# A change to a kernel

A Trainium2 kernel in raw Bass. Each change is traced through the code before it is run; then its result is given, and at the end why.

## The inputs

The reference program's inputs, by name, type and shape:

~~~text
L0_attn_x: float32 [4, 512, 128]
L0_attn_ln_g: float32 [128]
L0_attn_ln_b: float32 [128]
L0_attn_mh_g: float32 [8, 64]
L0_attn_mh_b: float32 [8, 64]
L0_attn_W_up_l: float32 [256, 128]
L0_attn_b_up_l: float32 [256]
L0_attn_W_up_r: float32 [512, 128]
L0_attn_b_up_r: float32 [512]
L0_attn_W_down: float32 [128, 512]
L0_attn_b_down: float32 [128]
L0_attn_conv_w: float32 [4]
L0_attn_conv_b: float32 []
L0_attn_W_skip: float32 [512, 256]
L0_attn_b_skip: float32 [512]
L0_attn_W_i: float32 [8, 256]
L0_attn_b_i: float32 [8]
L0_attn_W_f: float32 [8, 256]
L0_attn_b_f: float32 [8]
L0_attn_W_o: float32 [512, 256]
L0_attn_b_o: float32 [512]
L0_attn_W_q: float32 [512, 256]
L0_attn_b_q: float32 [512]
L0_attn_W_k: float32 [512, 256]
L0_attn_b_k: float32 [512]
L0_attn_W_v: float32 [512, 256]
L0_attn_b_v: float32 [512]
L0_ffn_w_router: float32 [128, 8]
L0_ffn_w1: float32 [8, 128, 512]
L0_ffn_b1: float32 [8, 512]
L0_ffn_w2: float32 [8, 512, 128]
L0_ffn_b2: float32 [8, 128]
~~~

## The kernel

This version passes the check below. Parts that the changes do not touch are left out, as marked.

~~~python
import math
from contextlib import ExitStack
import concourse.bass as bass
from concourse import mybir
F32 = mybir.dt.float32
F32R = mybir.dt.float32r
BF16 = mybir.dt.bfloat16
I32 = mybir.dt.int32
U32 = mybir.dt.uint32
ALU = mybir.AluOpType
ACT = mybir.ActivationFunctionType
AX_X = mybir.AxisListType.X
P = 128
D = 128
NT = 16
NB = 4
NC = 4
S = NC * P
# ... lines 19 to 25 left out
H = 8
HD = 64
HID = H * HD
NP_ = H // 2
# ... lines 30 to 52 left out
    def do(self, ins):
        self.did(ins)
        self.eng.wait_ge(self.sem, self.base + self.n)
# ... lines 56 to 58 left out
        self.before = self.base + self.n
# ... lines 60 to 63 left out
def macaron(nc, x, consts, colpack, rowpack, w_router, w1, w2, b2, wul, wult, wurt, wqt, wkt, wskt, wvt, wot,
# ... lines 65 to 69 left out
    with ExitStack() as ctx:
        def sb(name, shape, dt=F32):
            return ctx.enter_context(nc.sbuf_tensor(name, shape, dt))
# ... lines 73 to 89 left out
        WQH, WKH, WSKH = (sb(name, [P, 2, HID], F32R) for name in ("WQH", "WKH", "WSKH"))
        XCH = sb("XCH", [P, 2, 512], F32R)
        WVH, WOH, WURH, XTH = (sb(name, [P, HID], F32R) for name in ("WVH", "WOH", "WURH", "XTH"))
        WQL, WKL, WSKL = (sb(name, [P, 2, HID], F32R) for name in ("WQL", "WKL", "WSKL"))
# ... lines 94 to 118 left out
        SELQ = sb("SELQ", [P, NC, H * P], BF16)
# ... lines 120 to 146 left out
        MHALF = sb("MHALF", [P, NT])
# ... lines 148 to 164 left out
        F15 = sb("F15", [P, P])
        FL = sb("FL", [P, 2, P])
        AG = sb("AG", [P, 2, P])
        MM = sb("MM", [P, P])
        REST = sb("REST", [P, P])
        MHI, MMID = sb("MHI", [P, P], BF16), sb("MMID", [P, P], BF16)
        M3 = sb("M3", [P, P], BF16)
        ENDS, CARRY = sb("ENDS", [P, 2, NC]), sb("CARRY", [P, 2, NC])
        MIN, MINC = sb("MIN", [P, NC + 1]), sb("MINC", [P, NC])
        PAIR = sb("PAIR", [P, 2])
        GM = sb("GM", [P, 2, NC * NP_])
        IO = sb("IO", [P, 192])
        WHERE = sb("WHERE", [P, 16])
        SELR, DECLQ, HEADS = (sb(name, [P, P]) for name in ("SELR", "DECLQ", "HEADS"))
        CMASK, ROWM, PICK = sb("CMASK", [P, NC]), sb("ROWM", [P, NC * NP_]), sb("PICK", [P, NC, H])
        NMU, BIF = sb("NMU", [P, 2]), sb("BIF", [P, 2])
        AC = sb("AC", [P, NC, H])
        EW = sb("EW", [P, NC, H])
        DEC = sb("DEC", [P, NC, NP_])
        MINB = sb("MINB", [P, NC, NP_])
        E1 = sb("E1", [P, NP_, P])
        QS = sb("QS", [P, NP_, P])
        KW = sb("KW", [P, 2, H, HD])
        VX = sb("VX", [P, 2, H, HD + 1])
        RTH = sb("RTH", [P, HID])
        xn_flat = XN0[:, :, :].rearrange("p t w -> p (t w)")
        OT = xn_flat[:, 0:2 * HID].rearrange("p (i n) -> p i n", i=2)
        GR23 = sb("GR23", [P, 2, HID])
        GR = [xn_flat[:, 2 * HID:3 * HID], xn_flat[:, 3 * HID:4 * HID], GR23[:, 0, :], GR23[:, 1, :]]
        SK = [HT[:, i, :, :].rearrange("p c t -> p (c t)") for i in range(2)] + [SK23[:, i, :] for i in range(2)]
        DT = WVT[:, :, :].rearrange("p i (m t) -> p i m t", t=P)
        PT = WOT[:, :, :].rearrange("p i (m t) -> p i m t", t=P)
        w1r_flat = W1R[:, :, :].rearrange("p i n -> p (i n)")
        H2S = [w1r_flat[:, 0:HID].rearrange("p (h d) -> p h d", h=H),
               YB[:, :, :].rearrange("p j d -> p (j d)").rearrange("p (h d) -> p h d", h=H)]
        SQ = w1r_flat[:, HID:2 * HID].rearrange("p (h d) -> p h d", h=H)
        CS = sb("CS", [P, NP_, HD + 1])
        DN = sb("DN", [P, 2, 2, NP_])
        HS = sb("HS", [P, 4, H])
        OUT = sb("OUT", [P, HID])
        B2R = OUT[:, :].rearrange("p (j d) -> p j d", j=RING)
        OUTT = sb("OUTT", [P, FC, P])
        CREDIT = sb("CREDIT", [1, 13])
        x_loaded = [sem(f"x_loaded_{q}") for q in range(4)]
        first_loaded, consts_loaded, cols_loaded = sem("first_loaded"), sem("consts_loaded"), sem("cols_loaded")
        ffn_loaded, attn_loaded = sem("ffn_loaded"), sem("attn_loaded")
        cleared, constants_cast = sem("cleared"), sem("constants_cast")
        counted, picks_ready = sem("counted"), sem("picks_ready")
        bif_scaled, bif_full, carry_ready = sem("bif_scaled"), sem("bif_full"), sem("carry_ready")
        fill_made, out_stored = sem("fill_made"), sem("out_stored")
        slots_filled = [sem(f"slots_filled_{f}") for f in range(2)]
        dve_step, pool_step = sem("dve_step"), sem("pool_step")
        def per_ffn(name):
            return [sem(f"{name}_{f}") for f in range(2)]
        def per_ffn_ring(name, n=RING):
            return [[sem(f"{name}_{f}_{i}") for i in range(n)] for f in range(2)]
        var_ready, rstd_ready, xn_ready = per_ffn("var_ready"), per_ffn("rstd_ready"), per_ffn("xn_ready")
        xt_full, xt_copied, logits_full = per_ffn("xt_full"), per_ffn("xt_copied"), per_ffn("logits_full")
        shifted, exp_ready, onehot_ready = per_ffn("shifted"), per_ffn("exp_ready"), per_ffn("onehot_ready")
        ranks_full, pos_ready, scattered = per_ffn("ranks_full"), per_ffn("pos_ready"), per_ffn("scattered")
        eid_ready, xb_loaded = per_ffn("eid_ready"), per_ffn_ring("xb_loaded")
        xbt_full, xbt_copied, w1_copied = per_ffn("xbt_full"), per_ffn("xbt_copied"), per_ffn("w1_copied")
        idx_copied = per_ffn("idx_copied")
        h_full, relu_act, relu_dve = per_ffn("h_full"), per_ffn("relu_act"), per_ffn("relu_dve")
        y_full, y_ready, y_sent = per_ffn("y_full"), per_ffn("y_ready"), per_ffn_ring("y_sent")
        y_loaded, ffn_done = per_ffn_ring("y_loaded"), per_ffn("ffn_done")
        folds_ready, fold_full, folds_split = sem("folds_ready"), sem("fold_full"), sem("folds_split")
        skip_bias_ready = sem("skip_bias_ready")
        attn_consts = sem("attn_consts")
        w2_loaded, w_high, w_low = sem("w2_loaded"), sem("w_high"), sem("w_low")
        xt_high, xc_high, xc_low = sem("xt_high"), sem("xc_high"), sem("xc_low")
        a_var, a_rstd, z_ready, u_ready = sem("a_var"), sem("a_rstd"), sem("z_ready"), sem("u_ready")
        ubd_ready = sem("ubd_ready")
        pj_full, pj_free = sem("pj_full"), [sem(f"pj_free_{i}") for i in range(2)]
        tr_full, tr_free = sem("tr_full"), sem("tr_free")
        tanh_ready, xc_ready, rows_ready = sem("tanh_ready"), sem("xc_ready"), sem("rows_ready")
        rth_ready, m3_ready = sem("rth_ready"), sem("m3_ready")
        dm_full, dm_free, st_full, pt_ready = sem("dm_full"), sem("dm_free"), sem("st_full"), sem("pt_ready")
        hv_full, hv_read, cs_ready, qs_ready = sem("hv_full"), sem("hv_read"), sem("cs_ready"), sem("qs_ready")
        cen_ready, sq_ready, hvar_ready = sem("cen_ready"), sem("sq_ready"), sem("hvar_ready")
        hn_ready, outg_ready = sem("hn_ready"), sem("outg_ready")
        PJ = bank[0:2]
        TR, DM = bank[2], bank[3]
        SB = bank[4:6]
        NB_ = bank[6:8]
# ... lines 250 to 256 stand in the diff
        def pj_full_at(b, use):
            return pj_full, b * NPJ + PJ_USES.index(use) + 1
        def pj_read_at(b, use):
            return pj_free[pj_bank(use)], b * (NPJ // 2) + PJ_USES.index(use) // 2 + 2
        DM_USES = ["carry", "columns", *(f"{what}{c}" for c in range(NC) for what in ("even", "odd", "state"))]
        NDM = len(DM_USES)
        def dm_full_at(b, use):
            return dm_full, b * NDM + DM_USES.index(use) + 1
        def dm_read_at(b, use):
            return dm_free, b * NDM + DM_USES.index(use) + 2
        def tr_at(b, use):
            return b * NTR + TR_USES.index(use) + 1
        def tr_read_at(b, use):
            return tr_free, tr_at(b, use) + 1
        def tr_full_at(b, use):
            return tr_full, tr_at(b, use)
        block = ctx.enter_context(nc.Block())
        def over_blocks(eng, turn):
            for j in range(RING):
                turn(j, j, 0)
            with eng.Fori(1, NBLK // RING) as n:
                for j in range(RING):
                    turn(RING * n + j, j, n)
            for j in range(NBLK % RING):
                turn(NBLK // RING * RING + j, j, NBLK // RING)
        GROUPS = [[(0, NT // 2), (NT // 2, NT)], [(0, NT - 4), (NT - 4, NT)]]
        TAIL = NBLK // RING * RING
        @block.sync
        def _(sp):
            for q in range(4):
                sp.dma_start(X[:, 4 * q:4 * q + 4, :], x_v[:, 4 * q:4 * q + 4, :]).then_inc(x_loaded[q], 16)
            sp.dma_start(K[:, FIRST:], consts[:, FIRST:KEPT]).then_inc(consts_loaded, 16)
            sp.dma_start(COLS[:, :], colpack).then_inc(cols_loaded, 16)
            sp.dma_start(BROWS[:, :], rowpack[0:NBROW].partition_broadcast(P)).then_inc(cols_loaded, 16)
            sp.dma_start(ROWS[:, :], rowpack[NBROW:NBROW + NROW].partition_broadcast(P)).then_inc(cols_loaded, 16)
# ... lines 292 to 329 left out
        def _(pool):
            g = nc.gpsimd
            step = Steps(pool, pool_step)
            step.did(g.memset(MHALF[:, :], -0.5))
# ... lines 334 to 337 left out
            step.did(count(0, [[0, 1]], 0, 1))
            step.did(count(1, [[-Q, 3]], -Q, 1))
            step.did(count(4, [[8, 3]], 8, 0))
            step.did(count(8, [[2, 4]], 0, 0))
            step.did(count(16, [[0, 4], [1, Q]], 0, 0))
            step.settle()
            count(144, [[1, NC], [0, H]], 0, 0).then_inc(counted, 1)
            step.did(g.memset(FILL, 0.0))
            step.settle()
            def rstd(f, group):
                lo, hi = GROUPS[f][group]
                pool.wait_ge(var_ready[f], group + 1)
                g.tensor_tensor(LNA[:, 5, lo:hi], LNA[:, 4, lo:hi], MHALF[:, lo:hi], ALU.pow).then_inc(rstd_ready[f], 1)
            def token_numbers(f):
                step.do(g.tensor_copy(XN[f][:, :, D], const("token")))
            def ffn(f):
                if f == 0:
                    rstd(0, 0)
                rstd(f, 1)
                if f == 0:
                    pool.wait_ge(consts_loaded, 16)
                    g.tensor_copy(FILL[:, :, D], const("fill")).then_inc(fill_made, 1)
                    g.memset(ZB[:, :, :], 1.0)
                    g.memset(VX[:, :, :, :], 1.0).then_inc(cleared, 1)
                token_numbers(f)
                pool.wait_ge(slots_filled[f], 16)
                pool.wait_ge(pos_ready[f], 1)
                for t in range(NT):
                    g.indirect_dma_start(out=slots[f], out_offset=bass.IndirectOffsetOnAxis(ap=POS[:, t:t + 1], axis=0),
                                         in_=XN[f][:, t, :], in_offset=None).then_inc(scattered[f], 16)
                for k in range(NBLK):
                    j = k % RING
                    pool.wait_ge(y_ready[f], k + 1)
                    g.indirect_dma_start(out=by_token[f],
                                         out_offset=bass.IndirectOffsetOnAxis(ap=IDX[:, j:j + 1], axis=0),
                                         in_=YB[:, j, :], in_offset=None).then_inc(y_sent[f][j], 16)
            def norms(b):
                pool.wait_ge(a_var, b + 1)
                g.tensor_tensor(LA[:, 6:8, :], LA[:, 4:6, :], MHALF[:, 0:8].rearrange("p (i j) -> p i j", i=2),
                                ALU.pow).then_inc(a_rstd, 1)
            def add_bdown(b):
                pool.wait_ge(u_ready, b + 1)
                g.tensor_tensor(UB[:, :, :], UB[:, :, :],
                                row("bdown", D).unsqueeze(1).to_broadcast([P, 4, D]), ALU.add).then_inc(ubd_ready, 1)
            def head_norm(b, c):
                n = b * NC + c
                H2 = H2S[c % 2]
                pool.wait_ge(hvar_ready, n + 1)
                step.do(g.tensor_tensor(HS[:, 3, :], HS[:, 2, :], MHALF[:, 0:H], ALU.pow))
                step.do(g.tensor_tensor(H2[:, :, :], H2[:, :, :],
                                        HS[:, 3, :].unsqueeze(2).to_broadcast([P, H, HD]), ALU.mult))
                step.do(g.tensor_tensor(H2[:, :, :], H2[:, :, :],
                                        row("mhg", HID).rearrange("p (h d) -> p h d", h=H), ALU.mult))
                pool.wait_ge(*pj_read_at(b, f"s{c}"))
                g.tensor_tensor(H2[:, :, :].rearrange("p h d -> p (h d)"), H2[:, :, :].rearrange("p h d -> p (h d)"),
                                SK[c], ALU.add).then_inc(hn_ready, 1)
            def sequence(b, last):
                if not last:
                    norms(b + 1)
                else:
                    rstd(1, 0)
                head_norm(b, 0)
                if not last:
                    add_bdown(b + 1)
                for c in range(1, NC):
                    head_norm(b, c)
            ffn(0)
            pool.wait_ge(cols_loaded, 48)
            norms(0)
            add_bdown(0)
            with pool.Fori(0, NB - 1) as b:
                step.loop(b, 3 * NC)
                sequence(b, False)
            step.looped(NB - 1)
            sequence(NB - 1, True)
            ffn(1)
        @block.scalar
        def _(act):
            a = nc.scalar
            act.dma_start(K[:, 0:FIRST], consts[:, 0:FIRST]).then_inc(first_loaded, 16)
            act.dma_start(WR[:, :], w_router).then_inc(first_loaded, 16)
            for dst, src in ((WULT[:, :], wult), (WURT[:, :], wurt), (WQT[:, :, :], wqt),
                             (WKT[:, :, :], wkt), (WSKT[:, :, :], wskt), (WVT[:, :, :], wvt), (WOT[:, :, :], wot),
                             (WIFT[:, :, :], wift), (WDT[:, :, :], wdt)):
                act.dma_start(dst, src).then_inc(attn_loaded, 16)
            def xn_channels(f, q):
                act.wait_ge(xt_full[f], q + 1)
                a.activation(XNT[:, q, :], bank[q % 2][:, :], ACT.Copy).then_inc(xt_copied[f], 1)
            def ffn(f):
# ... lines 427 to 430 left out
                if f == 0:
# ... lines 432 to 435 left out
                    a.activation(SELQ[:, :, :].rearrange("p c (h s) -> p (c h) s", h=H),
                                 PICK[:, :, :].rearrange("p c h -> p (c h)").unsqueeze(2).to_broadcast([P, NC * H, P]),
# ... lines 438 to 484 left out
            def head_qk(b, m):
                use = f"q{m}" if m < 4 else f"k{m - 4}"
                act.wait_ge(*pj_full_at(b, use))
                i = pj_bank(use)
                a.activation(QKT[:, m, :], PJ[i][:, :], ACT.Identity, bias=col("bq", m)).then_inc(pj_free[i], 1)
            def head_columns(b):
# ... lines 491 to 493 left out
                a.activation(AC[:, :, :], cols[:, 0, :, 0:H], ACT.Copy)
                a.activation(EW[:, :, :], cols[:, 1, :, 0:H], ACT.Exp)
                a.activation(MINB[:, :, :], per_chunk[:, 1], ACT.Copy)
                a.activation(DEC[:, :, :], per_chunk[:, 0], ACT.Exp).then_inc(dm_free, 1)
                act.wait_ge(*dm_read_at(b, "columns"))
            def take(b, c, what):
                act.wait_ge(*pj_full_at(b, f"{what}{c}"))
                i = pj_bank(f"{what}{c}")
                if what == "v":
                    a.activation(VX[:, c % 2, :, 0:HD], PJ[i][:, :].rearrange("p (h d) -> p h d", h=H), ACT.Copy)\
                        .then_inc(pj_free[i], 1)
                elif what == "o":
                    a.activation(OT[:, c % 2, :], PJ[i][:, :], ACT.Tanh, scale=0.5).then_inc(pj_free[i], 1)
                elif what == "r":
                    a.activation(RTH[:, :], PJ[i][:, :], ACT.Tanh, scale=0.5).then_inc(rth_ready, 1)
                else:
                    a.activation(SK[c], PJ[i][:, :], ACT.Copy).then_inc(pj_free[i], 1)
            def decays(b, c, hf):
                n = b * NC + c
                act.wait_ge(pt_ready, 2 * n + 1)
                act.wait_ge(*dm_full_at(b, f"{('even', 'odd')[hf]}{c}"))
                for m in range(4):
                    h = 2 * m + hf
                    ins = a.activation(DT[:, hf, m, :], DM[:, m * P:(m + 1) * P], ACT.Exp, bias=AC[:, c, h:h + 1])
                ins.then_inc(dm_free, 1)
            def state_decays(b, c):
                n = b * NC + c
                act.wait_ge(qs_ready, n + 1)
                act.wait_ge(*dm_full_at(b, f"state{c}"))
                for m in range(4):
                    ins = a.activation(E1[:, m, :], DM[:, m * P:(m + 1) * P], ACT.Exp, bias=MINB[:, c, m:m + 1])
                ins.then_inc(dm_free, 1)
            def squares(b, c):
                act.wait_ge(cen_ready, b * NC + c + 1)
                a.activation(SQ[:, :, :], H2S[c % 2][:, :, :], ACT.Square).then_inc(sq_ready, 1)
            def out_t(b, c):
                act.wait_ge(*tr_full_at(b, f"o{c}"))
                a.activation(OUTT[:, :, :].rearrange("p m t -> p (m t)"), TR[:, :], ACT.Copy).then_inc(tr_free, 1)
            def chunk(b, c, last):
# ... lines 533 to 538 stand in the diff
                    take(*nxt, "v")
                if c == 3 and not last:
                    round_xc(b + 1)
                decays(b, c, 1)
                if c:
                    squares(b, c - 1)
                if last and c == 3:
                    xn_channels(1, 1)
                if nxt:
                    take(*nxt, "o")
                if c == 3 and not last:
                    head_gates(b + 1)
                state_decays(b, c)
                if nxt:
                    take(*nxt, "r")
                if c < NC - 1:
                    take(*nxt, "s")
                elif last:
# ... lines 557 to 575 stand in the diff
                head_qk(b + 1, 3)
                out_t(b, 2)
                for m in range(4, 8):
                    head_qk(b + 1, m)
                take(b + 1, 0, "s")
                head_columns(b + 1)
                decays(b + 1, 0, 0)
                out_t(b, 3)
            def split_weights():
                act.wait_ge(y_full[0], NBLK)
                act.wait_ge(attn_consts, 1)
                for high, weights in ((WQH, WQT), (WKH, WKT), (WSKH, WSKT)):
                    a.activation(high[:, :, :], weights[:, :, :], ACT.Copy).then_inc(w_high, 1)
            ffn(0)
            split_weights()
            head_in(0)
            head_silu(0)
            take(0, 0, "v")
            take(0, 0, "o")
            round_xc(0)
            head_gates(0)
            take(0, 0, "r")
            for m in range(8):
                head_qk(0, m)
            take(0, 0, "s")
            head_columns(0)
            decays(0, 0, 0)
            with act.Fori(0, NB - 1) as b:
                sequence(b, False)
            sequence(NB - 1, True)
            ffn(1)
        @block.tensor
        def _(pe):
            t_ = nc.tensor
            def mm(o, l, r, start=True, stop=True):
# ... lines 611 to 615 left out
            def xn_channels(f, q):
# ... lines 617 to 619 left out
                elif f == 1:
# ... lines 621 to 631 left out
            def ffn(f):
# ... lines 633 to 643 left out
                if f == 0:
# ... lines 645 to 659 left out
                    for i in range(2):
                        ins = mm(bank[3 - i][:, 2 * P:2 * P + 1], HEADS[32 * i:32 * i + H, :], col("bif", 0, 32 * i, 32 * i + H))
# ... lines 662 to 729 left out
            def head_carry(b):
                pe.wait_ge(carry_ready, b + 1)
                mm(dm_wait(b, "carry")[:, 0:2 * NC], SELR[:, :], ENDS[:, :, :].rearrange("p i c -> p (i c)"))\
                    .then_inc(dm_full, 1)
            def head_qk(b, high, low, name, between=None):
                if name == "q":
                    pe.wait_ge(xc_low, b + 1)
                for m in range(4):
                    if m == 1 and between:
                        between()
                    dst = pj_wait(b, f"{name}{m}")
                    for j in range(2):
                        at = slice(m * P, (m + 1) * P)
                        ins = mm3(dst[:, :], (high[:, j, at], low[:, j, at]), (XCH[:, j, :], XCL[:, j, :]),
                                  j == 0, j == 1)
                    ins.then_inc(pj_full, 1)
# ... lines 746 to 777 left out
            def state_decays(b, c):
                dm_wait(b, f"state{c}")
                for m in range(4):
                    ins = mm(DM[:, m * P:(m + 1) * P], SELQ[:, c, 2 * m * P + HD:2 * m * P + HD + P], M3[:, :])
                ins.then_inc(dm_full, 1)
            def scores(b, c):
                if c == 0:
                    pe.wait_ge(*pj_read_at(b, "k2"))
                    pe.wait_ge(*pj_read_at(b, "k3"))
                for m in range(4):
                    for hf in range(2):
                        rows = slice(hf * HD, (hf + 1) * HD)
# ... lines 790 to 793 left out
            def from_state(b, c):
# ... lines 795 to 801 left out
                for m in range(4):
                    for hf in range(2):
                        rows = slice(hf * HD, (hf + 1) * HD)
                        mm(NB_[hf][:, m * 65:(m + 1) * 65], QS[rows, m, :], CS[rows, m, :], m == 0, False)
            def to_state(b, c):
                pe.wait_ge(*pj_read_at(b, f"v{c}"))
                pe.wait_ge(*tr_read_at(b, f"k{c}"))
                dst = tr_wait(b, f"u{c}")
                for h in range(H):
                    rows = slice((h % 2) * HD, (h % 2 + 1) * HD)
                    ins = mm(dst[rows, (h // 2) * 65:(h // 2 + 1) * 65], KW[:, c % 2, h, :], VX[:, c % 2, h, :])
                ins.then_inc(tr_full, 1)
            def values(b, c):
                pe.wait_ge(*pj_read_at(b, f"v{c}"))
                for hf in range(2):
                    pe.wait_ge(pt_ready, 2 * (b * NC + c) + hf + 2)
                    for m in range(4):
                        ins = mm(NB_[hf][:, m * 65:(m + 1) * 65], PT[:, hf, m, :], VX[:, c % 2, 2 * m + hf, :],
                                 False, True)
                    ins.then_inc(hv_full, 1)
            def transpose_out(b, c):
                pe.wait_ge(outg_ready, b * NC + c + 2)
                dst = tr_wait(b, f"o{c}")
                for m in range(4):
                    ins = t_.transpose(dst[:, m * P:(m + 1) * P], OUT[:, m * P:(m + 1) * P], ident)
                ins.then_inc(tr_full, 1)
            def down_out(b, c):
                dst = tr_wait(b, f"d{c}")
                for m in range(4):
                    ins = mm(dst[:, 0:D], OUTT[:, m, :], WDT[:, m, :], m == 0, m == 3)
                ins.then_inc(tr_full, 1)
            def chunk(b, c, last):
                more = c < NC - 1
                nxt = (b, c + 1) if more else None if last else (b + 1, 0)
                if c:
                    decays(b, c, 0)
                    scores(b, c)
                else:
                    k_tokens(b, 0)
                if last and c == 3:
                    xn_channels(1, 0)
# ... lines 843 to 848 stand in the diff
                    xn_channels(1, 1)
                if more:
                    k_tokens(b, c + 1)
                elif not last:
                    head_gates(b + 1)
                state_decays(b, c)
                if last and c == 3:
                    xn_channels(1, 2)
                if nxt:
                    project(*nxt, "r")
                if more:
# ... lines 860 to 867 stand in the diff
                if c == 2 and not last:
# ... lines 869 to 875 stand in the diff
            def open_sequence(b):
                head_columns(b)
                pe.wait_ge(m3_ready, b + 1)
                decays(b, 0, 0)
                scores(b, 0)
            def sequence(b, last):
# ... lines 882 to 892 stand in the diff
                open_sequence(b + 1)
                transpose_out(b, 3)
                down_out(b, 3)
            ffn(0)
            head_z(0)
            head_x(0)
            project(0, 0, "v")
            project(0, 0, "o")
            head_gates(0)
            project(0, 0, "r")
            pe.wait_ge(w_low, 1)
            head_qk(0, WQH, WQL, "q", lambda: head_carry(0))
            head_qk(0, WKH, WKL, "k")
            project(0, 0, "s")
            open_sequence(0)
            with pe.Fori(0, NB - 1) as b:
                sequence(b, False)
            sequence(NB - 1, True)
            ffn(1)
        @block.vector
        def _(dve):
            v = nc.vector
            step = Steps(dve, dve_step)
            do, did = step.do, step.did
            def bc(ap, shape):
                return ap.unsqueeze(len(ap.shape)).to_broadcast(shape)
            def moments(st, w, n):
                did(v.tensor_tensor(w[:, 0, :], st[:, :, 1], st[:, :, 4], ALU.add))
                did(v.tensor_tensor(w[:, 1, :], st[:, :, 1], st[:, :, 4], ALU.subtract))
                do(v.tensor_tensor(w[:, 2, :], st[:, :, 2], st[:, :, 5], ALU.add))
                did(v.tensor_scalar(w[:, 0, :], w[:, 0, :], 0.5, None, ALU.mult))
                do(v.scalar_tensor_tensor(out=w[:, 1, :], in0=w[:, 1, :], scalar=0.25, in1=w[:, 1, :],
                                          op0=ALU.mult, op1=ALU.mult))
                do(v.scalar_tensor_tensor(out=w[:, 3, :], in0=w[:, 2, :], scalar=1.0 / n, in1=w[:, 1, :],
                                          op0=ALU.mult, op1=ALU.add))
# ... lines 928 to 933 left out
            def layer_moments(f, group):
# ... lines 935 to 939 left out
                step.settle()
# ... lines 941 to 947 left out
            def ffn(f):
# ... lines 949 to 962 left out
                rev = const("rev").unsqueeze(1).to_broadcast([P, NT, NE])
# ... lines 964 to 973 left out
                do(v.tensor_tensor(CMP[:, :, :], bc(INCL[:, :, NT - 1], [P, NE, NT]),
                                   const("thr").unsqueeze(1).to_broadcast([P, NE, NT]), ALU.is_gt))
# ... lines 976 to 988 left out
                do(v.tensor_tensor(BE[:, :, :], bc(const("blk"), [P, 24, NE]),
                                   EB[:, 1, :].unsqueeze(1).to_broadcast([P, 24, NE]), ALU.is_ge))
# ... lines 991 to 1038 left out
                if f == 0:
                    norm_moments(0)
                    scale_norm(0)
                    combine(0, 1)
                    low_xt(0)
                for q in range(2 - f, 4):
                    combine(f, q)
            def gate_masks():
# ... lines 1047 to 1060 left out
                did(v.tensor_scalar(HEADS[:, :].rearrange("p (a h) -> p a h", h=H),
                                    IO[:, 16:24].unsqueeze(1).to_broadcast([P, P // H, H]), where(10), None,
                                    ALU.is_equal))
                did(v.tensor_scalar(CMASK[:, :], IO[:, 144:144 + NC * H:H], where(4), None, ALU.is_equal))
# ... lines 1065 to 1070 left out
                step.settle()
                heads = IO[:, 16:24].unsqueeze(1).to_broadcast([P, NC, H])
                do(v.tensor_scalar(PICK[:, :, :], heads, where(10), where(0), ALU.is_equal, ALU.mult))
                v.scalar_tensor_tensor(out=PICK[:, :, :].rearrange("p c h -> p (c h)"), in0=IO[:, 144:144 + NC * H],
# ... lines 1075 to 1077 left out
                pairs = IO[:, 16:20].unsqueeze(1).to_broadcast([P, NC, NP_])
                do(v.tensor_scalar(rowm, pairs, where(11), where(1), ALU.is_equal, ALU.mult))
                did(v.tensor_tensor(rowm, rowm, bc(CMASK[:, :], [P, NC, NP_]), ALU.mult))
                did(v.tensor_scalar(DECLQ[:, :].rearrange("p (o e) -> p o e", o=2),
                                    bc(IO[:, 16:18], [P, 2, HD]), where(15), None, ALU.is_equal))
                step.settle()
            def attn_setup():
# ... lines 1085 to 1100 left out
                do(v.tensor_tensor(BSH[:, :, :], COLS[:, COL["bshift"]:COL["bshift"] + 8]
                                   .rearrange("p (j m) -> p j m", j=2),
                                   row("cw", 4).unsqueeze(1).to_broadcast([P, 2, 4]), ALU.mult))
                do(v.tensor_reduce(HBX[:, :], BSH[:, :, :], AX_X, ALU.add))
                did(v.tensor_scalar(HBX[:, :], HBX[:, :], row("cb", 1), 0.5, ALU.add, ALU.mult))
                did(v.tensor_scalar(WKT[:, :, :], WKT[:, :, :], HD ** -0.5, None, ALU.mult))
                did(v.tensor_scalar(COLS[:, COL["bk"]:COL["bk"] + 4], COLS[:, COL["bk"]:COL["bk"] + 4],
                                    HD ** -0.5, None, ALU.mult))
                did(v.tensor_scalar(WDT[:, :, :], WDT[:, :, :], 0.5, None, ALU.mult))
                v.tensor_scalar(col("bif"), col("bif"), 1.0 / CAP, None, ALU.mult).then_inc(bif_scaled, 1)
                for j in range(2):
                    for w in range(2):
                        did(v.tensor_copy(WIF4[:, j, w, :].rearrange("p (i h) -> p i h", h=H),
                                          WIFT[:, j, 32 * w:32 * w + H].unsqueeze(1).to_broadcast([P, COPIES, H])))
# ... lines 1115 to 1129 left out
                step.settle()
# ... lines 1131 to 1134 left out
                step.settle()
                v.memset(MIN[:, :], 0.0).then_inc(attn_consts, 1)
                dve.wait_ge(attn_consts, 1)
            def norm_moments(b):
                for j in range(4):
                    did(v.bn_stats(SA[:, j, :], X[:, bass.ds(b * 4 + j, 1), :].rearrange("p a d -> p (a d)")))
                step.settle()
# ... lines 1142 to 1146 left out
            def scale_norm(b):
                dve.wait_ge(a_rstd, b + 1)
                v.tensor_tensor(ZB[:, :, 1:], UB[:, :, 1:], bc(LA[:, 7, :], [P, 4, D - 1]), ALU.mult).then_inc(z_ready, 1)
                dve.wait_ge(z_ready, b + 1)
                v.tensor_tensor(UB[:, :, :], UB[:, :, :], bc(LA[:, 6, :], [P, 4, D]), ALU.mult).then_inc(u_ready, 1)
# ... lines 1152 to 1155 left out
            def low_weights():
                for i, (low, weights, high) in enumerate(((WQL, WQT, WQH), (WKL, WKT, WKH), (WSKL, WSKT, WSKH))):
                    dve.wait_ge(w_high, i + 5)
                    did(v.tensor_tensor(low[:, :, :], weights[:, :, :], high[:, :, :].bitcast(F32), ALU.subtract))
                step.settle()
                v.memset(CREDIT[:, 0:1], 0.0).then_inc(w_low, 1)
            def low_xt(b):
                dve.wait_ge(xt_high, b + 1)
                v.tensor_tensor(XTL[:, :], PJ[0][:, :], XTH[:, :].bitcast(F32), ALU.subtract).then_inc(pj_free[0], 1)
            def low_xc(b):
                dve.wait_ge(xc_high, b + 1)
                dve.wait_ge(*pj_full_at(b, "gates"))
                v.tensor_tensor(XCL[:, :, :], XC[:, :, :], XCH[:, :, :].bitcast(F32), ALU.subtract).then_inc(xc_low, 1)
            def silu(b):
                dve.wait_ge(tanh_ready, b + 1)
                v.scalar_tensor_tensor(out=XC[:, :, :], in0=TH, scalar=1.0, in1=YH,
                                       op0=ALU.add, op1=ALU.mult).then_inc(xc_ready, 1)
            def reset_state():
                did(v.memset(CS[:, :, 0:HD], 0.0))
                v.memset(CS[:, :, HD:HD + 1], 1.0).then_inc(cs_ready, 1)
            def gate_scans(b):
# ... lines 1177 to 1182 left out
                v.tensor_tensor(ENDS[:, :, :], bc(FL[:, :, P - 1], [P, 2, NC]),
                                CMASK[:, :].unsqueeze(1).to_broadcast([P, 2, NC]), ALU.mult).then_inc(carry_ready, 1)
            def gate_rows(b):
# ... lines 1186 to 1195 left out
                step.settle()
                v.tensor_tensor(GM[:, :, :], bc(PAIR[:, :], [P, 2, NC * NP_]),
                                ROWM[:, :].unsqueeze(1).to_broadcast([P, 2, NC * NP_]), ALU.mult).then_inc(rows_ready, 1)
# ... lines 1199 to 1204 left out
            def take_k(b, c):
# ... lines 1206 to 1208 left out
                v.tensor_tensor(KW[:, c % 2, :, :], TR[:, :].rearrange("p (h d) -> p h d", h=H),
                                bc(EW[:, c, :], [P, H, HD]), ALU.mult).then_inc(tr_free, 1)
# ... lines 1211 to 1215 left out
            def weigh(b, c, hf):
                n = b * NC + c
                dve.wait_ge(st_full, 2 * n + hf + 1)
                dve.wait_ge(*dm_read_at(b, f"{('even', 'odd')[hf]}{c}"))
                v.tensor_tensor(PT[:, hf, :, :].rearrange("p m t -> p (m t)"), SB[hf][:, :],
                                DT[:, hf, :, :].rearrange("p m t -> p (m t)"), ALU.mult).then_inc(pt_ready, 1)
            def scale_q(b, c):
                n = b * NC + c
                dve.wait_ge(*dm_read_at(b, f"state{c}"))
                v.tensor_tensor(QS[:, :, :], QT[:, :, c * P:(c + 1) * P], E1[:, :, :], ALU.mult).then_inc(qs_ready, 1)
            def new_state(b, c):
                dve.wait_ge(*tr_full_at(b, f"u{c}"))
                if c == 0:
                    dve.wait_ge(cs_ready, b + 1)
                do(v.tensor_tensor(CS[:, :, :], CS[:, :, :], bc(DEC[:, c, :], [P, NP_, HD + 1]), ALU.mult))
                v.tensor_tensor(CS[:, :, :], CS[:, :, :], TR[:, 0:260].rearrange("p (m d) -> p m d", m=4),
                                ALU.add).then_inc(tr_free, 1)
                dve.wait_ge(*tr_read_at(b, f"u{c}"))
            def divide(b, c):
                n = b * NC + c
                H2 = H2S[c % 2]
                sums = [NB_[hf][:, 0:260].rearrange("p (m d) -> p m d", m=4) for hf in range(2)]
                h2 = H2[:, :, :].rearrange("p (m two) d -> p two m d", two=2)
                for hf in range(2):
                    dve.wait_ge(hv_full, 2 * n + hf + 1)
                    did(v.tensor_scalar(DN[:, 0, hf, :], sums[hf][:, :, HD], 1.0, 2.0, ALU.max, ALU.mult))
                step.settle()
                do(v.reciprocal(DN[:, 1, :, :], DN[:, 0, :, :]))
                did(v.tensor_tensor(h2[:, 0], sums[0][:, :, 0:HD], bc(DN[:, 1, 0, :], [P, NP_, HD]), ALU.mult))
                step.settle()
                v.tensor_tensor(h2[:, 1], sums[1][:, :, 0:HD], bc(DN[:, 1, 1, :], [P, NP_, HD]), ALU.mult)\
                 .then_inc(hv_read, 1)
                dve.wait_ge(hv_read, n + 2)
            def centre(b, c):
                H2 = H2S[c % 2]
                dve.wait_ge(*pj_read_at(b, f"o{c}"))
                flat = H2[:, :, :].rearrange("p h d -> p (h d)")
                do(v.scalar_tensor_tensor(out=flat, in0=OT[:, c % 2, :], scalar=1.0, in1=flat,
                                          op0=ALU.add, op1=ALU.mult))
                do(v.tensor_reduce(HS[:, 0, :], H2[:, :, :], AX_X, ALU.add))
                do(v.tensor_scalar(HS[:, 0, :], HS[:, 0, :], 1.0 / HD, None, ALU.mult))
                v.tensor_tensor(H2[:, :, :], H2[:, :, :], bc(HS[:, 0, :], [P, H, HD]), ALU.subtract)\
                 .then_inc(cen_ready, 1)
            def variance(b, c):
                dve.wait_ge(sq_ready, b * NC + c + 1)
                do(v.tensor_reduce(HS[:, 1, :], SQ[:, :, :], AX_X, ALU.add))
                v.tensor_scalar(HS[:, 2, :], HS[:, 1, :], 1.0 / HD, 1e-6, ALU.mult, ALU.add).then_inc(hvar_ready, 1)
            def gate(b, c):
                H2 = H2S[c % 2]
                dve.wait_ge(hn_ready, b * NC + c + 2)
                dve.wait_ge(*pj_read_at(b, f"r{c}"))
                if c:
                    dve.wait_ge(*tr_full_at(b, f"o{c - 1}"))
                v.tensor_tensor(OUT[:, :], H2[:, :, :].rearrange("p h d -> p (h d)"), GR[c], ALU.mult)\
                 .then_inc(outg_ready, 1)
            def update_x(b, c):
                dve.wait_ge(*tr_full_at(b, f"d{c}"))
                t = X[:, bass.ds(b * 4 + c, 1), :].rearrange("p a d -> p (a d)")
                v.tensor_tensor(t, t, TR[:, 0:D], ALU.add).then_inc(tr_free, 1)
            def chunk(b, c, last):
# ... lines 1276 to 1325 stand in the diff
                gate(b, 3)
                if not last:
                    add_u(b + 1)
                    weigh(b + 1, 0, 0)
                update_x(b, 3)
            ffn(0)
            add_u(0)
            reset_state()
            silu(0)
            low_xc(0)
            gate_scans(0)
            take_r(0, 0)
            gate_rows(0)
            weigh(0, 0, 0)
            PER = 62
            with dve.Fori(0, NB - 1) as b:
                step.loop(b, PER)
                sequence(b, False)
            step.looped(NB - 1)
            sequence(NB - 1, True)
            dve.wait_ge(*tr_read_at(NB - 1, "d3"))
            ffn(1)
def _shape_constants(np):
    k = np.zeros((P, NCONST), np.float32)
    def put(name, a):
        at, w = CONST[name]
        k[:a.shape[0], at:at + w] = a
    p, c = np.arange(P)[:, None], np.arange(P)[None, :]
    put("ident", np.eye(P))
    put("tri", p < c)
    put("ones", np.ones((P, P)))
    put("mask", np.tile(np.where(p <= c, 0.0, NEG), (1, 4)))
    for part in range(3):
        k[32 * part:32 * part + H, CONST["sel"][0]:CONST["sel"][0] + H * P] = -np.repeat(np.eye(H), P, axis=1)
    put("decl", (np.arange(H)[:, None] % 2) == (np.arange(P)[None, :] >= HD))
    put("decr", (np.arange(H)[:, None] // 2) == np.arange(NP_)[None, :])
# ... lines 1362 to 1369 left out
def kernel(**inputs):
# ... lines 1371 to 1386 left out
    cols[0:H, COL["bif"]], cols[32:32 + H, COL["bif"]] = a["b_i"], a["b_f"]
# ... lines 1388 to 1390 left out
    gates[:, :, 0:H], gates[:, :, 32:32 + H] = kmajor(a["W_i"]), kmajor(a["W_f"])
# ... lines 1392 to 1409 left out
~~~

## The check

Each version is built for the chip and then run in the instruction-level simulator with its race detector on. The run must end, and the outputs must be finite and agree with the reference within bounds. A version can fail by a data race, a semaphore race, a deadlock, NaN or inf, wrong values, a read of memory that it has not written, or a refusal by the build. The simulator fills memory that was never written with NaN and refuses most reads of bytes that still belong to an earlier tile. The race detector takes semaphore waits and drains, with what follows from them, as order. Queue order serves between TensorE's matmuls and transposes, except in the row-tile case below; on another engine it does not order a compute instruction's write after an earlier compute instruction's read, whatever the distance. It also counts as data races, when nothing orders them, two engines on one PSUM bank and 32-partition quadrant, reads included; two matmuls from different row tiles of one tiling mode into one bank and quadrant; and two Pool instructions in which different Q7 cores both read or both write the same 16 partitions, the cores being counted from each operand's start partition. A wait on an engine's compute instruction covers its earlier compute instructions. Most reads of SBUF or PSUM bytes last written under another tensor's name are refused, padding included.

## Change 1, to the kernel above

~~~diff
--- before.py
+++ after.py
@@ -250,7 +250,7 @@
         PJ_USES = ["z", "x0", "x1", "v0", "o0", "gates", "r0", "q0", "q1", "q2", "q3", "k0", "k1", "k2", "k3", "s0",
                    *(f"{what}{c}" for c in range(1, NC) for what in "vors")]
         NPJ = len(PJ_USES)
-        TR_USES = ["k0", "k1", "u0", "k2", "u1", "k3", "o0", "u2", "d0", "o1", "d1", "o2", "d2", "o3", "d3"]
+        TR_USES = ["k0", "k1", "u0", "k2", "u1", "k3", "u2", "o0", "d0", "o1", "d1", "o2", "d2", "o3", "d3"]
         NTR = len(TR_USES)
         def pj_bank(use):
             return PJ_USES.index(use) % 2
@@ -533,6 +533,8 @@
                 nxt = (b, c + 1) if c < NC - 1 else None if last else (b + 1, 0)
                 if c:
                     decays(b, c, 0)
+                if c == 3:
+                    out_t(b, 0)
                 if last and c == 3:
                     xn_channels(1, 0)
                 if nxt:
@@ -557,19 +559,18 @@
                     xn_channels(1, 2)
                 if c == 2 and not last:
                     head_in(b + 1)
-                if c >= 2:
-                    out_t(b, c - 2)
-                if c == 2 and not last:
                     head_silu(b + 1)
             def sequence(b, last):
                 for c in range(NC):
                     chunk(b, c, last)
                 if last:
+                    out_t(b, 1)
+                    squares(b, 3)
                     out_t(b, 2)
-                    squares(b, 3)
                     out_t(b, 3)
                     return
                 head_qk(b + 1, 0)
+                out_t(b, 1)
                 head_qk(b + 1, 1)
                 squares(b, 3)
                 head_qk(b + 1, 2)
@@ -843,6 +844,8 @@
                 if nxt:
                     project(*nxt, "v")
                 decays(b, c, 1)
+                if c == 3:
+                    down_out(b, 0)
                 if nxt:
                     project(*nxt, "o")
                 if last and c == 3:
@@ -860,8 +863,6 @@
                     project(b, c + 1, "s")
                 if c == 2 and not last:
                     head_z(b + 1)
-                if c >= 2:
-                    transpose_out(b, c - 2)
                 from_state(b, c)
                 if more:
                     to_state(b, c)
@@ -869,7 +870,7 @@
                     head_x(b + 1)
                 values(b, c)
                 if c >= 2:
-                    down_out(b, c - 2)
+                    transpose_out(b, c - 2)
                 if last and c == 3:
                     for q in range(3):
                         logits(1, q)
@@ -882,11 +883,15 @@
                 for c in range(NC):
                     chunk(b, c, last)
                 if last:
+                    down_out(b, 1)
                     for c in (2, 3):
                         transpose_out(b, c)
                         down_out(b, c)
                     return
-                head_qk(b + 1, WQH, WQL, "q", lambda: head_carry(b + 1))
+                def after_first():
+                    down_out(b, 1)
+                    head_carry(b + 1)
+                head_qk(b + 1, WQH, WQL, "q", after_first)
                 transpose_out(b, 2)
                 head_qk(b + 1, WKH, WKL, "k", lambda: down_out(b, 2))
                 project(b + 1, 0, "s")
@@ -1276,50 +1281,51 @@
                 more = c < NC - 1
                 if c:
                     divide(b, c - 1)
+                    weigh(b, c, 0)
+                    if c == 3 and not last:
+                        silu(b + 1)
+                    centre(b, c - 1)
                     if c == 3:
                         update_x(b, 0)
-                        if not last:
-                            silu(b + 1)
-                    centre(b, c - 1)
-                    weigh(b, c, 0)
                 else:
                     take_k(b, 0)
                 if more:
                     take_k(b, c + 1)
-                if c >= 2:
-                    gate(b, c - 2)
                 weigh(b, c, 1)
-                if c == 1 and not last:
-                    scale_norm(b + 1)
-                if c:
-                    variance(b, c - 1)
                 scale_q(b, c)
                 if more:
                     take_r(b, c + 1)
+                elif not last:
+                    low_xc(b + 1)
+                if c:
+                    variance(b, c - 1)
                 if c == 0 and not last:
                     norm_moments(b + 1)
+                if c == 1 and not last:
+                    scale_norm(b + 1)
+                if c == 2 and not last:
+                    low_xt(b + 1)
+                if c >= 2:
+                    gate(b, c - 2)
                 if last and c == 0:
                     layer_moments(1, 0)
                 if last and c == 2:
                     layer_norm(1, 0)
-                if c == 2 and not last:
-                    low_xt(b + 1)
                 if more:
                     new_state(b, c)
-                if c == 3 and not last:
-                    low_xc(b + 1)
+                elif not last:
                     gate_scans(b + 1)
                     take_r(b + 1, 0)
             def sequence(b, last):
                 for c in range(NC):
                     chunk(b, c, last)
                 divide(b, 3)
-                update_x(b, 1)
                 centre(b, 3)
                 gate(b, 2)
                 if not last:
                     reset_state()
                 variance(b, 3)
+                update_x(b, 1)
                 if not last:
                     gate_rows(b + 1)
                 update_x(b, 2)
~~~

### Trace

1. The diff, in order.
- TR_USES: "u2" and "o0" swap, which changes the `tr_full`/`tr_free` counts on PSUM bank TR.
- ACT chunk: `out_t(b, 0)` moves to chunk 3 after `decays(b, 3, 0)`. The old `c >= 2` call goes, and `head_silu` follows `head_in`.
- ACT sequence: `out_t(b, 1)` goes behind `head_qk(b + 1, 0)`. In the last sequence it goes before `squares(b, 3)`.
- PE chunk: `down_out(b, 0)` goes after `decays(b, 3, 1)`, and `transpose_out(b, c - 2)` goes after `values`. PE sequence: `down_out(b, 1)` goes into the q hook or the tail.
- DVE chunk: `weigh(b, c, 0)` goes before `centre`. `update_x(b, 0)`, `silu`, `low_xc`, `scale_norm`, `low_xt`, `variance` and `gate` change places. These touch HS, H2S, OUT, PT, XC, XCL and X.
- DVE sequence: `update_x(b, 1)` goes after `variance(b, 3)`.

2. TR order: does PE issue its uses in list order? Chunk 0 gives k0, k1, u0. Chunk 1 gives k2, u1. Chunk 2 gives k3, then `to_state` u2, then `transpose_out` o0. Chunk 3 gives d0, then o1. After that come d1, o2, d2, o3, d3. This equals the new list, 15 entries with NTR unchanged.

DVE reads k0, k1, u0, k2, u1, k3, u2, d0, d1, d2, d3 and ACT reads o0, o1, o2, o3, all in the same order. Both engines' counts on `tr_free` fit. The body of `tr_wait` is left out; its counts come from the printed `tr_at`.

3. Does the new chunk 2 close a cycle? `transpose_out(b, 0)` waits on `outg_ready` from `gate(b, 0)`. On DVE this gate stands before `new_state(b, 2)`, which wants u2, and PE has issued u2 before o0. `low_xt(b + 1)` wants `xt_high` from ACT `head_in`, which follows `take(*nxt, "s")`. PE `head_z` stands before `from_state(b, 2)`, and DVE `take_r(b, 3)` has already read the bank of r3. No printed line closes a cycle.

4. Does chunk 3 close a cycle? `update_x(b, 0)` wants d0. PE d0 wants o0 read, by ACT `out_t(b, 0)` right after `decays(b, 3, 0)`, which asks for `pt_ready` at 2n+1, met by the weighs of chunk 2. `low_xc(b + 1)` wants "gates" full. PE `head_gates` comes before `state_decays(b, 3)`, and its input from `silu(b + 1)` is earlier on DVE. `gate(b, 2)` wants o1, issued after `values(b, 3)`, whose `pt_ready` counts come from weighs already passed. In the tail, d1 wants `out_t(b, 1)`, which follows `head_qk(b + 1, 0)`, and PE issues q0 before the hook. In the last sequence `out_t(b, 1)` precedes `squares(b, 3)`, and only then does DVE pass `variance(b, 3)` to read d1. PE `down_out(b, 1)` needs only the ACT read. No deadlock is seen.

5. OUTT and OUT: `out_t(b, 1)` waits for o1 full, and PE issued d0, which reads OUTT, before o1; that wait covers it. `gate(b, 1)` rewrites OUT after `dve.wait_ge(*tr_full_at(b, f"o{c - 1}"))`, so the o0 transposes are complete. Both close.

6. PT and `weigh(b, c, 0)` before `centre`: PE `values(b, c - 1)` reads PT[:, 0]. `divide(b, c - 1)` still comes first and waits for `hv_full` of both halves, so the overwrite is ordered.

7. H2S: `gate(b, 0)` reads H2S[0] in chunk 2 and `divide(b, 2)` writes it in chunk 3. Between them `new_state(b, 2)` has a `do`, a wait on a later DVE instruction, which covers the gate. In the last sequence nothing follows `gate(b, 1)` in chunk 3, but `divide(b, 3)` issues the two DN writes and calls `step.settle()` before writing H2S[1]. That also covers the gate. Closed.

8. SQ and OT: `squares(b, c - 1)` waits for `cen_ready` of `centre(b, c - 1)`, later on DVE than `variance(b, c - 2)` reading SQ. `take(*nxt, "o")` follows `squares`, so the `centre` read of OT is over. Closed.

9. HS rows cross between DVE and Pool. `variance` writes them: `v.tensor_scalar(HS[:, 2, :], HS[:, 1, :], ...).then_inc(hvar_ready, 1)`. Pool reads after `pool.wait_ge(hvar_ready, n + 1)`: `g.tensor_tensor(HS[:, 3, :], HS[:, 2, :], MHALF[:, 0:H], ALU.pow)`. HS has one row 2 and no ring. What stops `variance(b, 1)` from overwriting row 2 while Pool still has to read it for `head_norm(b, 0)`?

Before the change, chunk 2 ran `gate(b, 0)` and then `variance(b, 1)`. The gate's `dve.wait_ge(hn_ready, b * NC + c + 2)` covered Pool's whole head_norm(b, 0). After it, the order is `scale_q`, `take_r`, `variance(b, 1)`, `low_xt`, `gate(b, 0)`. The covering wait now comes after the write.

10. Is there another path from Pool's read to that write? Pool's printed signals in a sequence are `a_rstd` (from `norms(b + 1)`, before head_norm(b, 0)), `ubd_ready` and `hn_ready`, plus `pool_step`, on which Pool itself waits; `rstd_ready` in the last sequence also precedes head_norm.

The DVE waits on other engines from variance(b, 0) to variance(b, 1) are these. `scale_norm` waits for `a_rstd`, which is too early in Pool's order. `new_state(b, 1)` waits for TR u1. `divide(b, 1)` waits for `hv_full`. The `weigh`, `scale_q`, `centre`, `take_k` and `take_r` calls wait on PE and ACT. `variance(b, 1)` waits for `sq_ready`, which ACT raises after `cen_ready`. None goes through head_norm.

`add_bdown` raises `ubd_ready` after head_norm(b, 0). The bodies of `head_z` and `add_u` are left out, but both stand after variance(b, 1) in any chain that reaches DVE: head_z follows `project(b, 3, "r")` and `"s"` on PE, and add_u is at the sequence's end. Neither can bring the order in time.

11. A trip with numbers, b = 0: variance(0, 0) raises `hvar_ready` to 1 in chunk 1. Pool wakes for n = 0 and reads HS row 2. Meanwhile DVE may pass chunk 2 as far as variance(0, 1), since only gate(0, 0), with `hn_ready` >= 2, would hold it. In chunk 3 variance(0, 2) comes before gate(0, 1), so it is exposed against head_norm(0, 1) in the same way. variance(b, 3) still follows gate(b, 2), and variance(b, 0) follows the previous gate(b, 3), so those two are safe. The Trainium skill's architecture overview says the engines run in parallel and synchronize only through semaphores, so elapsed time gives no order here.

12. Remaining places: PER = 62 stays right, because the DVE edits permute calls without adding or removing a `did` or `do`. `update_x(b, 1)` after `variance(b, 3)` touches X and TR only. TH and YH are declared in lines left out, so whether the shorter ACT path to `head_silu` exposes an alias cannot be told. No operand changes shape, engine or memory, so the build has nothing new to refuse.

13. Weighing: the queue orders, TR counts, OUT, OUTT, PT, H2S and SQ hold, and no cycle is seen. The fault is the write of HS[:, 2, :] by variance(b, 1), unordered against Pool's pow read in head_norm(b, 0), first met in sequence 0, chunk 2. Timing would probably keep the values right, but the detector needs an ordering wait and none exists. The forecast is a data race.

Verdict before the run: it fails with a data race (chance of passing: 4 in 100).

### Result

The version failed with a data race.

~~~text
RaceCondition: Single-core race (core 0)
WRITE(HS) without proper synchronization with prior op READ(HS) which is Pool instruction #62, but this WRITE is only synchronized with Pool instructions through #61.
Prior Instruction I-423 :  PL TensorTensor wait:S[hvar_ready]>=R[Pool_tmp_420] out=[dt.float32@HS_set+24:[[32, 128], [1, 8]]] in=[dt.float32@HS_set+16:[[32, 128], [1, 8]], dt.float32@MHALF_set:[[16, 128], [1, 8]]] op=AluOpType.pow  update:S[pool_step]++1
Current Instruction I-4702 : DVE TensorScalarPtr wait:S[dve_step]>=R[DVE_tmp_4699] out=[dt.float32@HS_set+16:[[32, 128], [1, 8]]] in=[dt.float32@HS_set+8:[[32, 128], [1, 8]], 0.015625, 0.000001] op0=AluOpType.mult reverse0=False op1=AluOpType.add reverse1=False apply_transpose=False is_tensor_scalar_addr=False is_scalar_tensor_tensor=False is_tensor_tensor_scan=False negate_second_output=False  update:S[hvar_ready]++1
~~~

## Trying a fix

Steps 9 to 11 found this: DVE I-4702 in `variance` writes `HS_set+16`, row 2, against Pool's `pow` read I-423, instruction #62, ordered only through #61. Alternating the variance between rows 1 and 2, with sums in row 0, supplies two buffers and keeps the new order.

~~~diff
--- before.py
+++ after.py
@@ -384,5 +384,5 @@
                 H2 = H2S[c % 2]
                 pool.wait_ge(hvar_ready, n + 1)
-                step.do(g.tensor_tensor(HS[:, 3, :], HS[:, 2, :], MHALF[:, 0:H], ALU.pow))
+                step.do(g.tensor_tensor(HS[:, 3, :], HS[:, 1 + c % 2, :], MHALF[:, 0:H], ALU.pow))
                 step.do(g.tensor_tensor(H2[:, :, :], H2[:, :, :],
                                         HS[:, 3, :].unsqueeze(2).to_broadcast([P, H, HD]), ALU.mult))
@@ -1264,6 +1264,6 @@
             def variance(b, c):
                 dve.wait_ge(sq_ready, b * NC + c + 1)
-                do(v.tensor_reduce(HS[:, 1, :], SQ[:, :, :], AX_X, ALU.add))
-                v.tensor_scalar(HS[:, 2, :], HS[:, 1, :], 1.0 / HD, 1e-6, ALU.mult, ALU.add).then_inc(hvar_ready, 1)
+                do(v.tensor_reduce(HS[:, 0, :], SQ[:, :, :], AX_X, ALU.add))
+                v.tensor_scalar(HS[:, 1 + c % 2, :], HS[:, 0, :], 1.0 / HD, 1e-6, ALU.mult, ALU.add).then_inc(hvar_ready, 1)
             def gate(b, c):
                 H2 = H2S[c % 2]
~~~

A row now returns after two variances: `gate(b, 0)` precedes `variance(b, 2)`, and `gate(b, 1)` precedes `variance(b, 3)`. Row 0 is free because `sq_ready` follows `cen_ready`, and the next `centre` starts with a `do`. Space and PER stay unchanged. The remaining risk is a fault hidden behind the first, likeliest the earlier `head_silu` meeting an alias of TH or YH in the lines left out. A pass is more likely than not. Chance of passing: 73 in 100.

The patched version passed the check.

The pass confirms that alternating rows 1 and 2 removes the reported race and that sharing row 0 brings no new one; the patched version was not run on a chip. This cures the fault, adding no wait and undoing no line of the change. It gives up only the separate row for the sums. The forecast's alias of TH or YH, a guess at left-out lines, did not appear as a failure. That the `+ 2` in the wait on `hn_ready` stands for the gate's own `head_norm` rests on a first increment in left-out lines.

## Why change 1 failed

Queue position on DVE does not order Pool: by the check's message, and by the Trainium skill's architecture overview, engines synchronize only through semaphores. Before the change, the wait on `hn_ready` in `gate(b, c - 2)` stood ahead of `variance(b, c - 1)` and protected the single row. A late Pool read on a chip could take the next chunk's variance, so harm is possible there; not run.

The trace in hindsight. Steps 9 and 10 decided it and hold: the covering wait had moved behind the write, and no other path replaced it. Step 10 leaned in part on the left-out bodies of `head_z` and `add_u`, and the message bears out its conclusion.

The patched version keeps the reordering, so in the simulator its pass supports the findings on the TR order, deadlock, OUT, OUTT, PT, H2S and SQ, and shows no fault from the TH/YH alias that step 12 left open. Step 11's second pair, `variance(0, 2)` against `head_norm(0, 1)`, is also gone, since the two use rows 1 and 2. Step 13's "Timing would probably keep the values right" was a guess; not run.

To carry over. When a producer's call moves ahead of a consumer's call on the same engine, check every buffer that the producer rewrites, whether a single copy or a ring that may now be too short: the consumer's wait may have been the only thing ordering another engine's read of it.
